# A change to a kernel

A Trainium2 kernel in raw Bass. Each change is traced through the code before it is run; then its result is given, and at the end why.

## The inputs

The reference program's inputs, by name, type and shape:

~~~text
x: float32 [8, 256, 256]
ctx_512: float32 [8, 1601, 64]
L0_xattn_Wq: float32 [2048, 256]
L0_xattn_w_kc_q: float32 [16, 128, 192]
L0_xattn_w_kc_kv: float32 [16, 128, 64]
L0_xattn_W_qr: float32 [16, 192, 64]
L0_xattn_W_kr: float32 [16, 64, 64]
L0_xattn_Wo: float32 [256, 2048]
L0_ffn_W_r: float32 [256, 1]
L0_ffn_b_r: float32 [1]
L0_ffn_W1: float32 [256, 1024]
L0_ffn_b1: float32 [1024]
L0_ffn_W2: float32 [1024, 256]
L0_ffn_b2: float32 [256]
L0_ffn_position_ids: int32 [4, 512]
L0_ffn_cache_position: int32 [512]
L1_xattn_Wq: float32 [256, 256]
L1_xattn_Wkv_expand: float32 [512, 64]
L1_xattn_Wout: float32 [256, 256]
L1_ffn_Wg: float32 [256, 8]
L1_ffn_W1: float32 [8, 256, 352]
L1_ffn_W3: float32 [8, 256, 352]
L1_ffn_W2: float32 [8, 352, 256]
L1_ffn_sw1: float32 [256, 352]
L1_ffn_sw3: float32 [256, 352]
L1_ffn_sw2: float32 [352, 256]
~~~

## The kernel

This version passes the check below. Parts that the changes do not touch are left out, as marked.

~~~python
from contextlib import ExitStack
import numpy as np
import concourse.bass as bass
from concourse import mybir
ALU = mybir.AluOpType
ACT = mybir.ActivationFunctionType
F32 = mybir.dt.float32
F16 = mybir.dt.float16
BF16 = mybir.dt.bfloat16
U32 = mybir.dt.uint32
I32 = mybir.dt.int32
AX = mybir.AxisListType
P = 128
BF_NP = mybir.dt.np(BF16)
B, S, D = 8, 256, 256
L = 1601
# ... lines 17 to 19 left out
H0, K0, DC, DCQ, R0 = 16, 128, 64, 192, 64
LT = -(-L // P)
LLAST = L - (LT - 1) * P
HALF = DCQ // 2
EPS = 1e-5
NP0 = H0 // 2
# ... lines 26 to 32 stand in the diff
SHIFT_MUL = 1.0 / (SHIFT_ONE * SHIFT_ROWS)
# ... lines 34 to 53 left out
    link(nc.vector.scalar_tensor_tensor(out=tmp, in0=var, scalar=EPS, in1=tmp, op0=ALU.add, op1=ALU.mult))
    link(nc.vector.tensor_scalar(tmp, tmp, -0.5, 1.5, ALU.mult, ALU.add))
    link(nc.vector.tensor_tensor(rstd, rstd, tmp, ALU.mult))
def phase_prepare(nc, ctx, t, keep):
    def sb(name, shape, dt=F32):
        return ctx.enter_context(nc.sbuf_tensor(name, shape, dt))
    def sem(name):
        return new_semaphore(nc, name)
# ... lines 62 to 65 left out
    wA = w2p[:, :, 0:8 * P].rearrange("p g (t a k) -> p g t a k", t=2, k=P)
    wR = w2p[:, :, 8 * P:12 * P].rearrange("p g (t a k) -> p g t a k", t=2, k=REM)
    wqr = sb("a_wqr", [HALF, H0, 2, R0])
# ... lines 69 to 73 left out
    w2 = sb("a_w2", [P, H0, DK * DCQ])
# ... lines 75 to 80 stand in the diff
    sink = sb("a_sink", [P, LT, DC])
# ... lines 82 to 88 left out
    m_scale = sb("a_m_scale", [P, H0])
# ... lines 90 to 108 left out
    chain = sem("a_chain")
# ... lines 110 to 116 stand in the diff
    amax_ready, aall_ready = sem("amax_ready"), sem("aall_ready")
# ... lines 118 to 122 left out
    def pieces(h, part):
        g, rows = h // 2, w2[:, h, :].rearrange("p (a k) -> p a k", k=HALF)
# ... lines 125 to 128 left out
    with nc.Block() as block:
        @block.sync
        def _(sp):
# ... lines 132 to 163 left out
            sp.dma_start(keep["ident16"][:], t["ident16"]).then_inc(keep["in_ident16"], 16)
            sp.dma_start(keep["tabA"][:], t["tabA"]).then_inc(keep["in_tab"], 16)
            sp.dma_start(keep["tabB"][:], t["tabB"]).then_inc(keep["in_tab"], 16)
            sp.wait_ge(mzero_ready, 1)
            sp.dma_start(t["m_scr"].rearrange("g p c -> p g c"),
                         mzero.unsqueeze(1).broadcast_to([P, NP0, PQ])).then_inc(m_cleared, 16)
            sp.wait_ge(xl_done, 1)
            for i, part in enumerate((xh, xl)):
                sp.dma_start(keep["xb"][:, i], part[:, :, 0:S]).then_inc(keep["in_xb"], 16)
            sp.wait_ge(w_high, 3)
            sp.wait_ge(w_low, 3)
            sp.dma_start(keep["w2s"][:, 0:4 * P], wqk[:, 0:4 * P]).then_inc(keep["in_wA"], 16)
            sp.dma_start(keep["w2s"][:, 4 * P:6 * P], wqk[:, 4 * P:6 * P]).then_inc(keep["in_wR"], 16)
            sp.wait_ge(w_high, 3 * NP0)
            sp.wait_ge(w_low, 3 * NP0)
# ... lines 179 to 196 stand in the diff
        @block.gpsimd
        def _(pool):
# ... lines 199 to 202 left out
            for b in range(POOL_TURNS):
                pool.wait_ge(in_k[b], 32)
                if b >= 1:
                    pool.wait_ge(roped, b)
# ... lines 207 to 214 left out
                nc.gpsimd.tensor_tensor(kv[:, b], kv[:, b], r[:], ALU.add).then_inc(roped, 1)
            pool.wait_ge(roped, POOL_TURNS)
# ... lines 217 to 222 stand in the diff
                if h % 4 == 0:
# ... lines 224 to 300 left out
        def _(act):
# ... lines 302 to 336 left out
            for g in range(N_M):
# ... lines 338 to 345 left out
                nc.scalar.activation(m[:, 2 * g:2 * g + 2, :, :].rearrange("p h e d -> p (h e d)"),
                                     psD[n % 4][0:HALF, 0:4 * DC], ACT.Copy).then_inc(m_done, 1)
            for g in range(H0 // 2):
                n = A_WOT + g
                act.wait_ge(a_full, n + 1)
                nc.scalar.activation(woT[:, 2 * g:2 * g + 2, :].rearrange("k h e -> k (h e)"),
                                     psA[n % 4][:, :], ACT.Copy).then_inc(a_done, 1)
# ... lines 353 to 356 left out
            for g in range(N_VO):
                n = D_VO + g
                act.wait_ge(d_full, n + 1)
# ... lines 360 to 365 stand in the diff
            def link(ins):
                count[0] += 1
                ins.then_inc(chain, 1)
                dve.wait_ge(chain, count[0])
# ... lines 370 to 373 left out
            def x_low(g):
                n = D_XT + g
                dve.wait_ge(xh_done, g + 1)
                nc.vector.tensor_tensor(xl[:, :, 256 * g:256 * (g + 1)],
                                        psD[n % 4][:].rearrange("p (c s) -> p c s", c=DK),
                                        xh[:, :, 256 * g:256 * (g + 1)], ALU.subtract).then_inc(xl_done, 1)
# ... lines 380 to 437 left out
            dve.wait_ge(bound_ready, 1)
# ... lines 439 to 448 stand in the diff
                turn_context(b)
# ... lines 450 to 454 left out
def scale_heads(compute, keep, b, s):
    rows = keep["acc"][b % 2][:, s]
# ... lines 457 to 459 left out
def phase_attention0(nc, ctx, t, keep):
    def sb(name, shape, dt=F32):
        return ctx.enter_context(nc.sbuf_tensor(name, shape, dt))
    def sem(name):
        return new_semaphore(nc, name)
    QL = L // 4
    CHUNKS = [(0, QL), (QL, QL), (2 * QL, QL), (3 * QL, L - 3 * QL)]
    PASSES = 2 * len(CHUNKS)
    SPARE = L - 3 * QL
    AHEAD = 4
    V, KK1, xh, xl = keep["V"], keep["KK1"], keep["xh"], keep["xl"]
    kk1 = sb("c_kk1", [P, L], F16)
    kk2 = sb("c_kk2", [P, L], F16)
    kkm = sb("c_kkm", [P, L], F16)
    vb = sb("c_vb", [P, LT, 2 * DC + 1], F16)
    ident16 = keep["ident16"]
    kv, kscale = keep["kv"], keep["kscale"]
    tabA, tabB, w2s, ms, xb = (keep[name] for name in ("tabA", "tabB", "w2s", "ms", "xb"))
    in_tab, in_wA, in_wR, in_m, in_xb = (keep[name] for name in ("in_tab", "in_wA", "in_wR", "in_m", "in_xb"))
# ... lines 479 to 485 stand in the diff
    rest = [sb(f"c_rest{i}", [P, 4 * S if i < 3 else S], F16) for i in range(4)]
    exp_scale = [sb(f"c_exp_scale{i}", [P, 1]) for i in range(AHEAD)]
    mxp = sb("c_mxp", [P, ST, len(CHUNKS)])
    mrow = sb("c_mcol", [P, P], F16)
# ... lines 490 to 492 left out
    psS = [ctx.enter_context(nc.psum_tensor(f"c_psS{i}", [P, 1024], F32)) for i in range(2)]
    psM = ctx.enter_context(nc.psum_tensor("c_psM", [P, 2, 512], F32))
# ... lines 495 to 500 stand in the diff
    mx = psM[:, 1, SPARE + P // 2:SPARE + P // 2 + ST]
# ... lines 502 to 507 stand in the diff
    s_full, exp_done = sem("s_full"), sem("exp_done")
# ... lines 509 to 512 left out
    zeroed, filled = sem("c_zeroed"), sem("kk2_filled")
# ... lines 514 to 519 left out
    N = B * H0
    GROUPS = [(0, 4), (4, 8), (8, 12), (12, 13)]
# ... lines 522 to 524 left out
        for i, part in enumerate((xh, xl)):
            queue.dma_start(xb[:, i], part[:, :, bass.ds(b * S, S)]).then_inc(in_xb, 16)
    def refill_maxima(queue, b, c):
        c0, w = CHUNKS[c]
        queue.dma_start(kkm[:, c0:c0 + w], KK1[:, bass.ds(b * L + c0, w)]).then_inc(in_kkm[c], 16)
    def refill_scores(queue, b, g):
        c0, c1 = GROUPS[g][0] * P, min(GROUPS[g][1] * P, L)
        for part, rows in ((kk1, slice(0, P)), (kk2, slice(DC, P))):
            queue.dma_start(part[rows, c0:c1], KK1[rows, bass.ds(b * L + c0, c1 - c0)]).then_inc(in_kk[g], 16)
# ... lines 534 to 537 left out
    with nc.Block() as block:
        @block.sync
        def _(sp):
            def load_wA(p):
                sp.dma_start(w2s[:, 0:4 * P], t["w2_scr"][p % NP0, :, 0:4 * P]).then_inc(in_wA, 16)
            def load_wR(p):
# ... lines 544 to 549 stand in the diff
            sp.wait_ge(k1_done, 2)
            for c in range(2, len(CHUNKS)):
                refill_maxima(sp, 0, c)
            for p in range(2):
                sp.wait_ge(qA_full, p + 1)
                load_wA(p + 1)
                sp.wait_ge(qR_full, p + 1)
                load_wR(p + 1)
                sp.wait_ge(qk_full, p + 1)
                load_m(p + 1)
                if p == 0:
                    for g in range(4):
                        refill_scores(sp, 0, g)
                    sp.wait_ge(v_low, 1)
# ... lines 564 to 569 stand in the diff
            def step(n, p, u, last=None, x=None):
                if last is not None and u == 3:
                    sp.wait_ge(s_full, 4 * n + 3)
                    refill_scores(sp, last, 2)
# ... lines 574 to 586 stand in the diff
                if last is not None and u == 2:
                    sp.wait_ge(s_full, 4 * (n + 1) + 1)
                    refill_scores(sp, last, 0)
                if last is not None and u == 3:
# ... lines 591 to 593 left out
                    refill_values(sp, last, 1)
# ... lines 595 to 603 stand in the diff
                if last is not None and u == 2:
                    sp.wait_ge(s_full, 4 * (n + 1) + 2)
                    refill_scores(sp, last, 1)
                if last is not None and u == 3:
                    sp.wait_ge(pv_done, 4 * n + 7)
# ... lines 609 to 614 stand in the diff
                if last is not None and u == 3:
                    sp.wait_ge(pv_done, 4 * n + 8)
                    refill_values(sp, last, 3)
            def batch_steps(b, following):
                def four(j, last=None, x=None):
                    for u in range(AHEAD):
                        step(b * H0 + j * AHEAD + u, b * NP0 + j * (AHEAD // 2) + (AHEAD + u) // 2, u, last, x)
                with sp.Fori(0, H0 // AHEAD - 2) as j:
# ... lines 623 to 634 left out
            sp.wait_ge(summed, 2 * N + 2)
# ... lines 636 to 642 stand in the diff
                sp.wait_ge(in_v[g], 16 * (B + 1))
# ... lines 644 to 646 left out
            sp.wait_ge(in_m, 16 * (N // 2 + 3))
        @block.tensor
        def _(pe):
            def q_rows(out, weights, maxima_of=None):
                for c in range(DK):
                    for i, (w, x) in enumerate(((0, 0), (0, 1), (1, 0))):
                        if maxima_of is not None and c == DK - 1 and i == 2:
                            pe.wait_ge(mcol_done, 2 * maxima_of + 2)
# ... lines 655 to 679 stand in the diff
                if k == 0:
                    pe.wait_ge(qh_done, 4 * p + 4)
                if k == 1 and not (isinstance(n, int) and n == 0):
                    pe.wait_ge(shift_done, n)
                if not (isinstance(n, int) and n == 0 and k < ST):
                    pe.wait_ge(mx_done, PASSES * n + k - 1)
                c0, w = CHUNKS[c]
                pe.matmul(psM[:, st, 0:w], q1[slot][:, st * P:(st + 1) * P], kkm[:, c0:c0 + w],
# ... lines 688 to 690 left out
            def scores(n, g, slot, part=None):
# ... lines 692 to 695 left out
                for k in range(k0, k1):
                    one, i = divmod(k, hi - lo)
                    src, mov = ((kk1, q1), (kk2, q2))[one]
# ... lines 699 to 704 left out
            def values(n, g, part=None):
# ... lines 706 to 712 left out
                for i in range(lo + t0, lo + t1):
                    r = P if i < LT - 1 else LLAST
                    for st in range(ST):
                        c0 = (i - lo) * S + st * P
# ... lines 717 to 724 left out
            def turn_keys(n):
# ... lines 726 to 729 left out
                for i in range(lo, hi):
                    r = P if i < LT - 1 else LLAST
                    mm = pe.transpose(psK[n % 4][:, (i - lo) * P:(i - lo) * P + r], V[0:r, b, i, 0:2 * DC],
# ... lines 733 to 755 stand in the diff
            turn_keys(7)
# ... lines 757 to 777 left out
            pe.wait_ge(k1_done, 14)
# ... lines 779 to 792 stand in the diff
                    p = (AHEAD // 2) * j + (AHEAD + u) // 2
                    p2 = (AHEAD // 2) * j + (u + 2) // 2
# ... lines 795 to 807 stand in the diff
                    values(n, 0, (2, 4))
# ... lines 809 to 811 left out
                    scores(n + 1, 0, s1, (4, 8))
# ... lines 813 to 822 stand in the diff
                    scores(n + 1, 1, s1, (6, 8))
# ... lines 824 to 838 stand in the diff
                    rows, other = slice(u * DC, (u + 1) * DC), slice((1 - u) * DC, (2 - u) * DC)
                    nc.scalar.activation(q1[slot + u][other, :], q1[slot + u][rows, :], ACT.Copy).then_inc(qh_done, 1)
            def shift_copy(n, slot):
                act.wait_ge(shift_full, n + 1)
                for st in range(ST):
                    last = nc.scalar.activation(q2[slot][0:2 * SHIFT_ROWS, st * P:(st + 1) * P],
                                                shiftT[st * 2 * SHIFT_ROWS:(st + 1) * 2 * SHIFT_ROWS, :], ACT.Copy)
                last.then_inc(shift_done, 1)
            def exp(n, g, slot):
                lo, hi = GROUPS[g]
                r = P if hi < LT else LLAST
                w = (hi - lo) * S
                act.wait_ge(s_full, 4 * n + g + 1)
                act.wait_ge(in_kk[(g + 2) % 4], 32 * ((n + (g + 2) // 4) // H0) + 32)
                act.wait_ge(pv_done, 4 * n + g + 1)
                nc.scalar.activation(prob[g][0:r, 0:w], psS[g % 2][0:r, 0:w], ACT.Exp, bias=keep["ln1024"][0:r, :],
                                     scale=exp_scale[slot][0:r, :]).then_inc(exp_done, 1)
# ... lines 856 to 858 left out
            def keys_copy(n):
# ... lines 860 to 862 left out
                nc.scalar.activation(KK1[:, b * L + lo * P:b * L + lo * P + w], psK[n % 4][:, 0:w],
                                     ACT.Copy).then_inc(k1_done, 1)
# ... lines 865 to 867 left out
                v_top(b)
# ... lines 869 to 875 stand in the diff
            v_top(5)
            keys_copy(4)
            keys_copy(5)
# ... lines 879 to 904 stand in the diff
                    nc.scalar.activation(acc[u % 2][:].rearrange("p s w -> p (s w)"), psV[:, 0:ST * W],
# ... lines 906 to 924 stand in the diff
                for e in range(2):
                    rows, other = slice(e * REM, (e + 1) * REM), slice((1 - e) * REM, (2 - e) * REM)
                    nc.vector.tensor_tensor(ropeB[other, 2, :], psQ[rows, 0:S], tabB[rows, 2 * S:3 * S],
                                            ALU.mult).then_inc(turnR, 1)
            def cos_second(p):
                dve.wait_ge(turnR, 3 * p + 2)
# ... lines 931 to 943 stand in the diff
                if st == 0:
                    dve.wait_ge(in_kkm[(c + 1) % len(CHUNKS)],
                                16 * ((n + (c + 1) // len(CHUNKS)) // H0) + 16)
                nc.vector.tensor_reduce(mxp[:, st, c:c + 1], psM[:, st, 0:CHUNKS[c][1]], AX.X,
                                        ALU.max).then_inc(mx_done, 1)
            def scale_of(n, slot):
                nc.vector.tensor_scalar(exp_scale[slot][:], keep["qk_scale"][:, bass.ds(head(n), 1)], 1.0, None,
                                        ALU.mult).then_inc(mx_joined, 1)
            def join(n):
# ... lines 953 to 961 left out
                nc.vector.scalar_tensor_tensor(out=mcol[:, :, SHIFT_ROWS:2 * SHIFT_ROWS], in0=m,
                                               scalar=-SHIFT_MUL, in1=mcol[:, :, 0:SHIFT_ROWS],
                                               op0=ALU.mult, op1=ALU.subtract).then_inc(mcol_done, 1)
            def v_rest(b):
                dve.wait_ge(v_high, b + 1)
                nc.vector.scalar_tensor_tensor(out=V[:, b, :, 0:DC], in0=kv[:, b], scalar=kscale[:, 0:1],
                                               in1=V[:, b, :, DC:2 * DC], op0=ALU.mult,
                                               op1=ALU.subtract).then_inc(v_low, 1)
            for slot in range(AHEAD):
                nc.vector.memset(q2[slot][2 * SHIFT_ROWS:DC, :], 0.0).then_inc(zeroed, 1)
            nc.vector.memset(mrow[:, ST * 2 * SHIFT_ROWS:P], 0.0).then_inc(zeroed, 1)
# ... lines 973 to 980 stand in the diff
            cos_second(0)
            add_second(0)
# ... lines 983 to 985 left out
# ... lines 986 to 993 stand in the diff
            v_rest(5)
            reduce_max(0, 4)
            reduce_max(0, 5)
            v_rest(6)
            reduce_max(0, 6)
            reduce_max(0, 7)
# ... lines 1000 to 1005 left out
# ... lines 1006 to 1011 stand in the diff
                    n = AHEAD * j + u
# ... lines 1013 to 1032 stand in the diff
                    reduce_max(n + 2, 7)
# ... lines 1034 to 1041 left out
        def _(pool):
            def rest_of(n, g):
# ... lines 1044 to 1046 left out
                pool.wait_ge(in_v[g], 16 * (n // H0) + 16)
# ... lines 1048 to 1053 stand in the diff
                                        ALU.add).then_inc(summed, 1)
# ... lines 1055 to 1058 left out
            pool.wait_ge(filled, 2)
# ... lines 1060 to 1065 stand in the diff
            with pool.Fori(0, N // AHEAD) as j:
                for u in range(AHEAD):
                    n = AHEAD * j + u
                    rest_of(n, 1)
# ... lines 1070 to 1075 stand in the diff
    POOL_TILES = 3
    def __init__(self, nc, ctx, keep, x, xn, xT, tag, banks):
        def sb(name, shape, dt=F32):
            return ctx.enter_context(nc.sbuf_tensor(tag + name, shape, dt))
        def sem(name):
            return new_semaphore(nc, tag + name)
# ... lines 1082 to 1100 left out
    def vector(self, dve):
        nc = self.nc
        count = [0]
        def link(ins):
            count[0] += 1
            ins.then_inc(self.chain, 1)
            dve.wait_ge(self.chain, count[0])
# ... lines 1108 to 1148 left out
FT = DFF // P
# ... lines 1150 to 1153 left out
def phase_project0_ffn0(nc, ctx, t, keep, ahead, x, xn):
    def sb(name, shape, dt=F32):
        return ctx.enter_context(nc.sbuf_tensor("e_" + name, shape, dt))
    def sem(name):
        return new_semaphore(nc, "e_" + name)
# ... lines 1159 to 1165 left out
    raw, wcol, count = sb("raw", [P, NT]), sb("wcol", [P, NT]), sb("count", [P, NT])
# ... lines 1167 to 1177 left out
    w2 = sb("w2", [P, FT, D])
    sel = sb("sel", [P, NT])
    selb = sb("selb", [P, NT], BF16)
    slot = sb("slot", [P, NT])
# ... lines 1182 to 1252 left out
            def link(ins):
                dve.wait_ge(chain, mark(ins))
# ... lines 1255 to 1506 left out
def phase_qkv1(nc, ctx, keep, ahead, x, xn, xT, qT, kT, v):
    def sb(name, shape, dt=F32):
        return ctx.enter_context(nc.sbuf_tensor("f_" + name, shape, dt))
    def sem(name):
        return new_semaphore(nc, "f_" + name)
# ... lines 1512 to 1671 left out
def phase_attention1(nc, ctx, t, keep, ahead, early, last, x, xn, xT, qT, kT, v):
    def sb(name, shape, dt=F32):
        return ctx.enter_context(nc.sbuf_tensor("g_" + name, shape, dt))
    def sem(name):
        return new_semaphore(nc, "g_" + name)
# ... lines 1677 to 1687 left out
    psS = [ctx.enter_context(nc.psum_tensor(f"g_psS{i}", [P, 1024], F32)) for i in range(2)]
# ... lines 1689 to 1693 left out
    s_full = sem("s_full")
# ... lines 1695 to 1718 left out
    with nc.Block() as block:
# ... lines 1720 to 1747 left out
        def _(pool):
# ... lines 1749 to 1752 left out
            def rows_of(b):
                pool.wait_ge(seeded, b + 1)
                count = [0]
                def link(ins):
                    count[0] += 1
                    ins.then_inc(pool_rounds, 1)
                    pool.wait_ge(pool_rounds, 4 * ROUNDS * b + count[0])
# ... lines 1760 to 1779 left out
        def _(pe):
            def scores(b, k, u):
                js, w, st = unit(k)
                hh = k // 3
                slot = psS[k % 2]
# ... lines 1785 to 1788 left out
                for i in range(2):
                    rows = slice(i * 64, (i + 1) * 64)
# ... lines 1791 to 1928 left out
        def _(dve):
# ... lines 1930 to 1954 left out
            def add(b):
                dve.wait_ge(p_full, b + 1)
                rows = x[:, bass.ds(b * ST, ST), :]
# ... lines 1958 to 2013 left out
RW = D + 2
FT1 = [(0, 128), (128, 128), (256, 96)]
def phase_moe(nc, ctx, t, keep, early, last, x, rows, xT):
    def sb(name, shape, dt=F32):
        return ctx.enter_context(nc.sbuf_tensor("m_" + name, shape, dt))
    def sem(name):
        return new_semaphore(nc, "m_" + name)
    FTN = len(FT1)
# ... lines 2022 to 2026 left out
    w2 = [sb(f"w2_{i}", [P, FTN, D]) for i in range(2)]
# ... lines 2028 to 2044 left out
    slot = sb("slot", [P, NT])
# ... lines 2046 to 2048 left out
    psH = [ctx.enter_context(nc.psum_tensor(f"m_psH{i}", [P, 512], F32)) for i in range(4)]
# ... lines 2050 to 2076 left out
    with nc.Block() as block:
# ... lines 2078 to 2131 left out
        def _(pe):
            def hidden(n, a1, a3, moving, part):
                for f in part:
                    f0, fw = FT1[f]
                    slot = psH[f]
# ... lines 2137 to 2284 left out
        def _(dve):
            count = [0]
            def link(ins):
                count[0] += 1
                ins.then_inc(chain, 1)
                dve.wait_ge(chain, count[0])
# ... lines 2291 to 2436 left out
def build(nc, t):
    LIVE.clear()
    with ExitStack() as whole:
        def sb(ctx, name, shape, dt=F32):
            return ctx.enter_context(nc.sbuf_tensor(name, shape, dt))
# ... lines 2442 to 2451 left out
        keep = {
# ... lines 2453 to 2460 left out
            "in_ident": new_semaphore(nc, "in_ident"),
# ... lines 2462 to 2468 stand in the diff
            "kv": kv.rearrange("p (b t d) -> p b t d", b=B, t=LT),
            "xh": sb(layer0, "xh", [P, DK, B * S], F16),
            "xl": sb(layer0, "xl", [P, DK, B * S], F16),
        }
        keep["wvo_made"] = sb(layer0, "wvo_made", [P, H0 // 2, D])
        keep["tabA"] = sb(layer0, "c_tabA", [P, 3 * S])
        keep["tabB"] = sb(layer0, "c_tabB", [P, 3 * S])
        keep["w2s"] = sb(layer0, "c_w2s", [P, DK * PQ])
        keep["ms"] = sb(layer0, "c_ms", [P, 3, P])
# ... lines 2478 to 2486 left out
        rows = sb(whole, "xn_rows", [P, NT, RW])
# ... lines 2488 to 2560 left out
~~~

## The check

Each version is built for the chip and then run in the instruction-level simulator with its race detector on. The run must end, and the outputs must be finite and agree with the reference within bounds. A version can fail by a data race, a semaphore race, a deadlock, NaN or inf, wrong values, a read of memory that it has not written, or a refusal by the build. The simulator fills memory that was never written with NaN and refuses most reads of bytes that still belong to an earlier tile.

## Change 1, to the kernel above

~~~diff
--- before.py
+++ after.py
@@ -26,7 +26,8 @@
 PQ = 3 * P
 REM = HALF - (P - HALF)
 QK_TOP = 2.0 ** 14
-W_TOP = 2.0 ** 12
+W_TOP = 2.0 ** 10
+M_UP = 2.0 ** 8
 TURN_GROWTH = 1.4143
 SHIFT_ONE = 2.0 ** 15
 SHIFT_ROWS = 16
@@ -75,6 +76,8 @@
     rT = sb("a_rT", [R0, H0, DCQ + DC])
     m = sb("a_m", [HALF, H0, 2, DC])
     wvo = keep["wvo_made"]
+    m2 = w2[:].rearrange("p h c -> p (h c)")[0:HALF, 0:H0 * 2 * DC].bitcast(F16).rearrange(
+        "p (t h e d) -> p t h e d", t=2, h=H0, e=2)
     mzero = wvo[:].rearrange("p g d -> p (g d)")[:, 0:PQ]
     rot = [sb(f"a_rot{i}", [P, LT, DC]) for i in range(2)]
     cosk = sb("a_cosk", [P, LT, DC])
@@ -110,7 +113,8 @@
     consts, agg_done = sem("a_consts"), sem("a_agg_done")
     var_ready, root_ready, xln_ready = sem("var_ready"), sem("root_ready"), sem("xln_ready")
     norms_ready, b2_ready, bound_ready = sem("norms_ready"), sem("b2_ready"), sem("bound_ready")
-    m_scaled, m_stored, stored = sem("m_scaled"), sem("m_stored"), sem("a_stored")
+    m_scaled, m_high, m_low = sem("m_scaled"), sem("m_high"), sem("m_low")
+    m_stored, stored = keep["m_stored"], sem("a_stored")
     mzero_ready, m_cleared = sem("mzero_ready"), sem("m_cleared")
     wnorm_ready = sem("wnorm_ready")
     kv_zeroed, rotated, kv_turned, roped = sem("kv_zeroed"), sem("rotated"), sem("kv_turned"), sem("roped")
@@ -179,18 +183,18 @@
             sp.dma_start(t["w2_scr"].rearrange("g p c -> p g c"),
                          wqk[:, 0:H0 * DK * DCQ].rearrange("p (g c) -> p g c", g=NP0)).then_inc(stored, 16)
             sp.wait_ge(m_cleared, 16)
-            sp.wait_ge(m_scaled, 1)
-            mp = m[:].rearrange("p (g u) e d -> p g u e d", u=2)
+            mp = m2.rearrange("p t (g u) e d -> p t g u e d", u=2)
+            scr = t["m_scr"].bitcast(F16)
             for e in range(2):
-                c0 = e * P
-                sp.dma_start(t["m_scr"][:, 0:HALF, c0:c0 + DC].rearrange("g p d -> p g d"),
-                             mp[:, :, 0, e, :]).then_inc(m_stored, 16)
-                sp.dma_start(t["m_scr"][:, HALF:P, c0 + DC:c0 + 2 * DC].rearrange("g p d -> p g d"),
-                             mp[0:P - HALF, :, 1, e, :]).then_inc(m_stored, 16)
-                sp.dma_start(t["m_scr"][:, e * REM:(e + 1) * REM, 2 * P + DC:PQ].rearrange("g p d -> p g d"),
-                             mp[P - HALF:HALF, :, 1, e, :]).then_inc(m_stored, 16)
-            sp.wait_ge(m_stored, 16 * 6)
-            sp.dma_start(keep["ms"][:], t["m_scr"][0].rearrange("p (a b) -> p a b", a=3)).then_inc(keep["in_m"], 16)
+                for part, ready in ((0, m_high), (1, m_low)):
+                    sp.wait_ge(ready, e + 1)
+                    c0, c2 = (2 * e + part) * P, (4 + part) * P
+                    sp.dma_start(scr[:, 0:HALF, c0:c0 + DC].rearrange("g p d -> p g d"),
+                                 mp[:, part, :, 0, e, :]).then_inc(m_stored, 16)
+                    sp.dma_start(scr[:, HALF:P, c0 + DC:c0 + 2 * DC].rearrange("g p d -> p g d"),
+                                 mp[0:P - HALF, part, :, 1, e, :]).then_inc(m_stored, 16)
+                    sp.dma_start(scr[:, e * REM:(e + 1) * REM, c2 + DC:c2 + 2 * DC].rearrange("g p d -> p g d"),
+                                 mp[P - HALF:HALF, part, :, 1, e, :]).then_inc(m_stored, 16)
             sp.wait_ge(keep["in_wA"], 16)
             sp.wait_ge(keep["in_wR"], 16)
             sp.wait_ge(stored, 16)
@@ -217,6 +221,10 @@
             pool.wait_ge(amax_ready, B)
             nc.gpsimd.partition_all_reduce(aall[:], amax[:], P, bass.bass_isa.ReduceOp.max
                                            ).then_inc(aall_ready, 1)
+            for e in range(2):
+                pool.wait_ge(m_high, e + 1)
+                nc.gpsimd.tensor_tensor(m2[:, 1, :, e, :], m[:, :, e, :], m2[:, 0, :, e, :],
+                                        ALU.subtract).then_inc(m_low, 1)
         @block.tensor
         def _(pe):
             for h in range(H0):
@@ -360,6 +368,9 @@
                 nc.scalar.activation(wvo[:, 2 * g:2 * g + 2, :].rearrange("p g e -> p (g e)"),
                                      psD[n % 4][:, :], ACT.Copy).then_inc(vo_done, 1)
             nc.scalar.activation(warm[:], eps[:], ACT.Exp)
+            for e in range(2):
+                act.wait_ge(m_scaled, e + 1)
+                nc.scalar.activation(m2[:, 0, :, e, :], m[:, :, e, :], ACT.Copy).then_inc(m_high, 1)
         @block.vector
         def _(dve):
             count = [0]
@@ -439,10 +450,11 @@
             link(nc.vector.reciprocal(bound[:], bound[:]))
             link(nc.vector.tensor_scalar(keep["qscale"][:], bound[:], QK_TOP, None, ALU.mult))
             link(nc.vector.tensor_tensor(m_scale[:], keep["qscale"][:], w_norm[:], ALU.mult))
-            link(nc.vector.tensor_scalar(m_scale[:], m_scale[:], 1.0 / W_TOP, None, ALU.mult))
-            nc.vector.tensor_tensor(
-                m[:], m[:], m_scale[0:HALF, :].unsqueeze(2).unsqueeze(3).broadcast_to([HALF, H0, 2, DC]),
-                ALU.mult).then_inc(m_scaled, 1)
+            link(nc.vector.tensor_scalar(m_scale[:], m_scale[:], M_UP / W_TOP, None, ALU.mult))
+            for e in range(2):
+                nc.vector.tensor_tensor(
+                    m[:, :, e, :], m[:, :, e, :], m_scale[0:HALF, :].unsqueeze(2).broadcast_to([HALF, H0, DC]),
+                    ALU.mult).then_inc(m_scaled, 1)
             link(nc.vector.tensor_scalar(keep["qk_scale"][:], keep["qscale"][:], kscale[:, 0:1], None, ALU.mult))
             link(nc.vector.reciprocal(keep["qk_scale"][:], keep["qk_scale"][:]))
             for b in range(POOL_TURNS + 1, B):
@@ -479,7 +491,11 @@
     wA = w2s[:, 0:4 * P].bitcast(F16).rearrange("p (t c e k) -> p t c e k", t=2, c=DK, e=2)
     wR = w2s[:, 4 * P:6 * P].bitcast(F16).rearrange("p (t c k) -> p t c k", t=2, c=DK)
     ropeB = sb("c_ropeB", [P, 3, S])
+    ropeA = sb("c_ropeA", [P, 2 * S])
     roped = sb("c_roped", [P, 3, S])
+    ropedH = sb("c_ropedH", [P, 3, S], F16)
+    ropedL = sb("c_ropedL", [P, 3, S], F16)
+    msp = ms[:].rearrange("p a b -> p (a b)").bitcast(F16).rearrange("p (e t k) -> p e t k", e=3, t=2)
     q1 = [sb(f"c_q1_{i}", [P, S], F16) for i in range(AHEAD)]
     q2 = [sb(f"c_q2_{i}", [P, S], F16) for i in range(AHEAD)]
     prob = [sb(f"c_prob{i}", [P, 4 * S if i < 3 else S]) for i in range(4)]
@@ -495,6 +511,7 @@
     psQ = ctx.enter_context(nc.psum_tensor("c_psQ", [P, 512], F32))
     psV = ctx.enter_context(nc.psum_tensor("c_psV", [P, 512], F32))
     psK = [psS[i // 2][:, (i % 2) * 512:(i % 2 + 1) * 512].bitcast(F16) for i in range(4)]
+    ahead_q = psS[1][:, S:3 * S]
     FIRST = 7
     KEYS = [(b, lo, hi) for b in range(B) for lo, hi in ((0, FIRST), (FIRST, LT))]
     shiftT = psM[:, 1, SPARE:SPARE + P // 2].bitcast(F16)
@@ -502,6 +519,7 @@
     qA_full, qR_full, qk_full = sem("qA_full"), sem("qR_full"), sem("qk_full")
     turnA, turnR = sem("turnA"), sem("turnR")
     ropedA, ropedR = sem("ropedA"), sem("ropedR")
+    rh_done, rl_done = sem("rh_done"), sem("rl_done")
     qh_done, ql_done = sem("qh_done"), sem("ql_done")
     mx_full, mx_done, mx_joined, mcol_done = sem("mx_full"), sem("mx_done"), sem("mx_joined"), sem("mcol_done")
     shift_full, shift_done = sem("shift_full"), sem("shift_done")
@@ -544,6 +562,8 @@
                 sp.dma_start(w2s[:, 4 * P:6 * P], t["w2_scr"][p % NP0, :, 4 * P:6 * P]).then_inc(in_wR, 16)
             def load_m(p):
                 sp.dma_start(ms[:], t["m_scr"][p % NP0].rearrange("p (a b) -> p a b", a=3)).then_inc(in_m, 16)
+            sp.wait_ge(keep["m_stored"], 16 * 12)
+            load_m(0)
             sp.wait_ge(k1_done, 1)
             for c in range(2):
                 refill_maxima(sp, 0, c)
@@ -564,6 +584,8 @@
                     sp.wait_ge(v_ones, B)
                     for g in range(4):
                         refill_values(sp, 0, g)
+            sp.wait_ge(qA_full, 3)
+            load_wA(3)
             sp.wait_ge(v_low, B)
             sp.wait_ge(k1_done, 2 * B)
             sp.sem_inc(sent[0], 16)
@@ -574,13 +596,13 @@
                     sp.wait_ge(s_full, 4 * n + 4)
                     refill_scores(sp, last, 3)
                 if u % 2 == 0:
-                    sp.wait_ge(qA_full, p + 1)
-                    load_wA(p + 1)
-                else:
                     sp.wait_ge(qR_full, p + 1)
                     load_wR(p + 1)
-                    if x is not None and u == 3:
+                    if x is not None and u == 2:
                         refill_x(sp, x)
+                else:
+                    sp.wait_ge(qA_full, p + 2)
+                    load_wA(p + 2)
                 if last is not None and u == 1:
                     sp.wait_ge(mx_full, PASSES * (n + 2) + 2)
                     refill_maxima(sp, last, 0)
@@ -595,9 +617,6 @@
                 if last is not None and u == 1:
                     sp.wait_ge(mx_full, PASSES * (n + 2) + 4)
                     refill_maxima(sp, last, 1)
-                if u % 2 == 1:
-                    sp.wait_ge(qk_full, p + 1)
-                    load_m(p + 1)
                 if last is not None and u == 1:
                     sp.wait_ge(mx_full, PASSES * (n + 2) + 6)
                     refill_maxima(sp, last, 2)
@@ -609,6 +628,9 @@
                     refill_values(sp, last, 2)
                 sp.wait_ge(summed, 2 * n + 2)
                 sp.dma_start(t["acc_scr"][n], acc[(u + 1) % 2][:, :, DC:2 * DC]).then_inc(sent[(u + 1) % 2], 16)
+                if u % 2 == 0:
+                    sp.wait_ge(qk_full, p + 1)
+                    load_m(p + 1)
                 if last is not None and u == 1:
                     sp.wait_ge(mx_full, PASSES * (n + 2) + 8)
                     refill_maxima(sp, last, 3)
@@ -636,7 +658,7 @@
             sp.dma_start(t["acc_scr"][N], acc[1][:, :, DC:2 * DC]).then_inc(sent[1], 16)
             for u in range(2):
                 sp.wait_ge(sent[u], 16 + 16 * (N // 2))
-            sp.wait_ge(in_wA, 16 * (N // 2 + 3))
+            sp.wait_ge(in_wA, 16 * (N // 2 + 4))
             sp.wait_ge(in_wR, 16 * (N // 2 + 3))
             for g in range(4):
                 sp.wait_ge(in_kk[g], 32 * (B + 1))
@@ -655,25 +677,33 @@
                         mm = pe.matmul(out, weights[:, w, c], xb[:, x, c, :],
                                        start=(c == 0 and i == 0), stop=(c == DK - 1 and i == 2))
                 return mm
-            def q_first(p, e, maxima_of=None):
+            def q_first(p, e, out, maxima_of=None):
                 if e == 0:
                     pe.wait_ge(in_xb, 32 * (p // NP0) + 32)
                     pe.wait_ge(in_wA, 16 * (p + 1))
-                    if not isinstance(p, int) or p > 0:
-                        pe.wait_ge(ql_done, 2 * p)
-                        pe.wait_ge(qh_done, 4 * p - 2)
-                mm = q_rows(psQ[:, e * S:(e + 1) * S], wA[:, :, :, e], maxima_of)
+                mm = q_rows(out[:, e * S:(e + 1) * S], wA[:, :, :, e], maxima_of)
                 if e == 1:
                     mm.then_inc(qA_full, 1)
             def q_second(p, maxima_of=None):
                 pe.wait_ge(in_wR, 16 * (p + 1))
-                pe.wait_ge(ropedA, p + 1)
+                pe.wait_ge(turnA, 3 * p + 3)
+                if not isinstance(p, int) or p > 0:
+                    pe.wait_ge(ropedR, p)
                 q_rows(psQ[:, 0:S], wR, maxima_of).then_inc(qR_full, 1)
-            def q_lat(p):
-                pe.wait_ge(ropedR, p + 1)
+            def q_lat_high(p):
+                pe.wait_ge(rh_done, 2 * p + 2)
                 pe.wait_ge(in_m, 16 * (p + 1))
+                if not isinstance(p, int) or p > 0:
+                    pe.wait_ge(ql_done, 2 * p)
                 for e in range(3):
-                    mm = pe.matmul(psQ[:, S:2 * S], ms[:, e, :], roped[:, e, :], start=(e == 0), stop=(e == 2))
+                    for part in range(2):
+                        pe.matmul(psQ[:, S:2 * S], msp[:, e, part, :], ropedH[:, e, :],
+                                  start=(e == 0 and part == 0), stop=False, skip_group_check=True)
+            def q_lat_low(p):
+                pe.wait_ge(rl_done, 2 * p + 2)
+                for e in range(3):
+                    mm = pe.matmul(psQ[:, S:2 * S], msp[:, e, 0, :], ropedL[:, e, :],
+                                   start=False, stop=(e == 2), skip_group_check=True)
                 mm.then_inc(qk_full, 1)
             def maxima(n, p, k, slot):
                 c, st = divmod(k, ST)
@@ -733,23 +763,26 @@
                                       ident16[0:r, 0:r])
                 mm.then_inc(kt_full, 1)
             pe.sem_inc(pv_done, 4)
-            q_first(0, 0)
-            q_first(0, 1)
+            q_first(0, 0, psQ)
+            q_first(0, 1, psQ)
             pe.wait_ge(keep["in_ident16"], 16)
             turn_keys(0)
             turn_keys(1)
             q_second(0)
             turn_keys(2)
             turn_keys(3)
-            q_lat(0)
+            q_lat_high(0)
+            q_lat_low(0)
             turn_keys(4)
             turn_keys(5)
             for c in range(len(CHUNKS)):
                 pe.wait_ge(in_kkm[c], 16)
             maxima(0, 0, 0, 0)
             maxima(0, 0, 1, 0)
-            q_first(1, 0)
-            q_first(1, 1)
+            pe.wait_ge(ql_done, 2)
+            pe.wait_ge(ropedR, 1)
+            q_first(1, 0, psQ)
+            q_first(1, 1, psQ)
             maxima(0, 0, 2, 0)
             turn_keys(6)
             maxima(0, 0, 3, 0)
@@ -779,14 +812,18 @@
             scores(0, 0, 0)
             maxima(1, 0, 2, 1)
             maxima(1, 0, 3, 1)
-            q_lat(1)
+            q_first(2, 0, psV)
+            q_first(2, 1, psV)
+            q_lat_high(1)
             maxima(1, 0, 4, 1)
             pe.wait_ge(k1_done, 16)
             scores(0, 1, 0)
+            q_lat_low(1)
             maxima(1, 0, 5, 1)
             maxima(1, 0, 6, 1)
             maxima(1, 0, 7, 1)
             scores(0, 2, 0, (0, 6))
+            pe.wait_ge(turnA, 9)
             with pe.Fori(0, N // AHEAD) as j:
                 for u in range(AHEAD):
                     n = AHEAD * j + u
@@ -795,13 +832,13 @@
                     s1, s2 = (u + 1) % AHEAD, (u + 2) % AHEAD
                     scores(n, 2, u, (6, 8))
                     scores(n, 3, u)
+                    if u % 2 == 1:
+                        q_first(p + 1, 0, ahead_q)
                     values(n, 0, (0, 1))
-                    if u % 2 == 0:
-                        q_first(p, 0)
                     maxima(n + 2, p2, 0, s2)
                     values(n, 0, (1, 2))
-                    if u % 2 == 0:
-                        q_first(p, 1, maxima_of=n + 1)
+                    if u % 2 == 1:
+                        q_first(p + 1, 1, ahead_q, maxima_of=n + 1)
                     else:
                         q_second(p, maxima_of=n + 1)
                     shift(n + 1)
@@ -813,10 +850,10 @@
                     maxima(n + 2, p2, 2, s2)
                     values(n, 1, (2, 4))
                     maxima(n + 2, p2, 3, s2)
+                    if u % 2 == 1:
+                        pe.wait_ge(turnA, 3 * p + 6)
                     scores(n + 1, 1, s1, (0, 2))
                     values(n, 2, (0, 1))
-                    if u % 2 == 1:
-                        q_lat(p)
                     maxima(n + 2, p2, 4, s2)
                     scores(n + 1, 1, s1, (2, 6))
                     maxima(n + 2, p2, 5, s2)
@@ -824,15 +861,27 @@
                     values(n, 2, (1, 4))
                     maxima(n + 2, p2, 6, s2)
                     values(n, 3)
+                    if u % 2 == 0:
+                        q_lat_high(p)
                     scores(n + 1, 2, s1, (0, 6))
+                    if u % 2 == 0:
+                        q_lat_low(p)
                     maxima(n + 2, p2, 7, s2)
         @block.scalar
         def _(act):
-            def q_high(p, slot):
+            def rope_high(p, blocks, ready):
+                act.wait_ge(ready, p + 1)
+                if not isinstance(p, int) or p > 0:
+                    act.wait_ge(qk_full, p)
+                nc.scalar.activation(ropedH[:, blocks, :], roped[:, blocks, :], ACT.Copy).then_inc(rh_done, 1)
+            def q_high(p, slot, after=None):
                 act.wait_ge(qk_full, p + 1)
+                if after is not None:
+                    act.wait_ge(s_full, 4 * after + 4)
                 for u in range(2):
                     rows = slice(u * DC, (u + 1) * DC)
-                    nc.scalar.activation(q1[slot + u][rows, :], psQ[rows, S:2 * S], ACT.Copy).then_inc(qh_done, 1)
+                    nc.scalar.activation(q1[slot + u][rows, :], psQ[rows, S:2 * S], ACT.Copy,
+                                         scale=1.0 / M_UP).then_inc(qh_done, 1)
             def q_other(p, slot):
                 act.wait_ge(qh_done, 4 * p + 2)
                 for u in range(2):
@@ -869,7 +918,9 @@
             keys_copy(0)
             keys_copy(1)
             v_top(4)
+            rope_high(0, slice(0, 2), ropedA)
             keys_copy(2)
+            rope_high(0, slice(2, 3), ropedR)
             keys_copy(3)
             q_high(0, 0)
             q_other(0, 0)
@@ -879,26 +930,33 @@
             v_top(6)
             keys_copy(6)
             v_top(7)
+            rope_high(1, slice(0, 2), ropedA)
             for n in range(7, 13):
                 keys_copy(n)
             keys_copy(13)
             shift_copy(0, 0)
             keys_copy(14)
             keys_copy(15)
+            rope_high(1, slice(2, 3), ropedR)
             exp(0, 0, 0)
+            exp(0, 1, 0)
             q_high(1, 2)
-            exp(0, 1, 0)
+            q_other(1, 2)
             with act.Fori(0, N // AHEAD) as j:
                 for u in range(AHEAD):
                     n = AHEAD * j + u
-                    if u % 2 == 0:
-                        q_other((AHEAD // 2) * j + (u + 2) // 2, (u + 2) % AHEAD)
+                    p = (AHEAD // 2) * j + (AHEAD + u) // 2
                     exp(n, 2, u)
+                    if u % 2 == 1:
+                        q_high(p, u - 1, after=n)
                     shift_copy(n + 1, (u + 1) % AHEAD)
                     exp(n, 3, u)
                     exp(n + 1, 0, (u + 1) % AHEAD)
                     if u % 2 == 1:
-                        q_high((AHEAD // 2) * j + (AHEAD + u) // 2, u - 1)
+                        q_other(p, u - 1)
+                    else:
+                        rope_high(p, slice(0, 2), ropedA)
+                        rope_high(p, slice(2, 3), ropedR)
                     exp(n + 1, 1, (u + 1) % AHEAD)
                     act.wait_ge(pv_done, 4 * n + 8)
                     act.wait_ge(sent[u % 2], 16 * (2 * j + u // 2) + 16)
@@ -906,19 +964,18 @@
                                          ACT.Copy).then_inc(pv_drained, 1)
         @block.vector
         def _(dve):
-            def turn_first(p):
+            def turn_first(p, src):
                 dve.wait_ge(qA_full, p + 1)
-                if not isinstance(p, int) or p > 0:
-                    dve.wait_ge(qk_full, p)
                 for e in range(2):
-                    nc.vector.tensor_tensor(ropeB[:, 1 - e, :], psQ[:, e * S:(e + 1) * S],
+                    nc.vector.tensor_tensor(ropeB[:, 1 - e, :], src[:, e * S:(e + 1) * S],
                                             tabB[:, e * S:(e + 1) * S], ALU.mult).then_inc(turnA, 1)
-            def cos_first(p):
-                dve.wait_ge(turnA, 3 * p + 2)
-                nc.vector.tensor_tensor(psQ[:], psQ[:], tabA[:, 0:2 * S], ALU.mult).then_inc(turnA, 1)
+            def cos_first(src):
+                nc.vector.tensor_tensor(ropeA[:], src[:, 0:2 * S], tabA[:, 0:2 * S], ALU.mult).then_inc(turnA, 1)
             def add_first(p):
                 dve.wait_ge(turnA, 3 * p + 3)
-                nc.vector.tensor_tensor(roped[:, 0:2, :].rearrange("p e s -> p (e s)"), psQ[:],
+                if not isinstance(p, int) or p > 0:
+                    dve.wait_ge(rl_done, 2 * p - 1)
+                nc.vector.tensor_tensor(roped[:, 0:2, :].rearrange("p e s -> p (e s)"), ropeA[:],
                                         ropeB[:, 0:2, :].rearrange("p e s -> p (e s)"), ALU.add).then_inc(ropedA, 1)
             def turn_second(p):
                 dve.wait_ge(qR_full, p + 1)
@@ -931,13 +988,16 @@
                 nc.vector.tensor_tensor(psQ[:, 0:S], psQ[:, 0:S], tabA[:, 2 * S:3 * S], ALU.mult).then_inc(turnR, 1)
             def add_second(p):
                 dve.wait_ge(turnR, 3 * p + 3)
+                if not isinstance(p, int) or p > 0:
+                    dve.wait_ge(rl_done, 2 * p)
                 nc.vector.tensor_tensor(roped[:, 2, :], psQ[:, 0:S], ropeB[:, 2, :], ALU.add).then_inc(ropedR, 1)
             def q_low(p, slot):
                 dve.wait_ge(qh_done, 4 * p + 2)
                 for u in range(2):
                     rows = slice(u * DC, (u + 1) * DC)
-                    nc.vector.tensor_tensor(q2[slot + u][DC:P, :], psQ[rows, S:2 * S], q1[slot + u][rows, :],
-                                            ALU.subtract).then_inc(ql_done, 1)
+                    nc.vector.scalar_tensor_tensor(out=q2[slot + u][DC:P, :], in0=psQ[rows, S:2 * S],
+                                                   scalar=1.0 / M_UP, in1=q1[slot + u][rows, :],
+                                                   op0=ALU.mult, op1=ALU.subtract).then_inc(ql_done, 1)
             def reduce_max(n, k):
                 c, st = divmod(k, ST)
                 dve.wait_ge(mx_full, PASSES * n + k + 1)
@@ -973,8 +1033,8 @@
             v_rest(0)
             dve.wait_ge(zeroed, AHEAD + 1)
             dve.wait_ge(in_tab, 32)
-            turn_first(0)
-            cos_first(0)
+            turn_first(0, psQ)
+            cos_first(psQ)
             add_first(0)
             v_rest(1)
             turn_second(0)
@@ -986,8 +1046,8 @@
             q_low(0, 0)
             reduce_max(0, 0)
             reduce_max(0, 1)
-            turn_first(1)
-            cos_first(1)
+            turn_first(1, psQ)
+            cos_first(psQ)
             add_first(1)
             reduce_max(0, 2)
             reduce_max(0, 3)
@@ -1006,6 +1066,9 @@
             add_second(1)
             for k in range(PASSES):
                 reduce_max(1, k)
+                if k == 5:
+                    turn_first(2, psV)
+                    cos_first(psV)
             q_low(1, 2)
             with dve.Fori(0, N // AHEAD) as j:
                 for u in range(AHEAD):
@@ -1013,20 +1076,21 @@
                     p = (AHEAD // 2) * j + (AHEAD + u) // 2
                     join(n + 1)
                     reduce_max(n + 2, 0)
-                    if u % 2 == 0:
-                        turn_first(p)
-                        cos_first(p)
+                    if u % 2 == 1:
+                        turn_first(p + 1, ahead_q)
+                        cos_first(ahead_q)
                     else:
                         turn_second(p)
                         cos_second(p)
                     reduce_max(n + 2, 1)
-                    if u % 2 == 1:
-                        add_second(p)
-                    for k in range(2, 6):
-                        reduce_max(n + 2, k)
                     if u % 2 == 0:
                         add_first(p)
-                    else:
+                    reduce_max(n + 2, 2)
+                    if u % 2 == 0:
+                        add_second(p)
+                    for k in range(3, 6):
+                        reduce_max(n + 2, k)
+                    if u % 2 == 1:
                         q_low(p, u - 1)
                     reduce_max(n + 2, 6)
                     scale_of(n + 2, (u + 2) % AHEAD)
@@ -1048,6 +1112,12 @@
                 high = prob[g][:].bitcast(BF16).rearrange("p (c t) -> p c t", t=2)[:, :, 1]
                 nc.gpsimd.tensor_tensor(rest[g][0:r, 0:w], prob[g][0:r, 0:w], high[0:r, 0:w],
                                         ALU.subtract).then_inc(rest_done, 1)
+            def rope_low(p, blocks, count):
+                pool.wait_ge(rh_done, 2 * p + count)
+                if not isinstance(p, int) or p > 0:
+                    pool.wait_ge(qk_full, p)
+                nc.gpsimd.tensor_tensor(ropedL[:, blocks, :], roped[:, blocks, :], ropedH[:, blocks, :],
+                                        ALU.subtract).then_inc(rl_done, 1)
             def total(n, i):
                 pool.wait_ge(pv_drained, n + 1)
                 nc.gpsimd.tensor_tensor(acc[i][:, :, DC:2 * DC], acc[i][:, :, DC:2 * DC], acc[i][:, :, 0:DC],
@@ -1060,6 +1130,9 @@
             for b in range(B):
                 nc.gpsimd.memset(V[:, b, :, 2 * DC:2 * DC + 1], 1.0).then_inc(v_ones, 1)
             nc.gpsimd.memset(acc[1][:], 0.0).then_inc(acc_zeroed, 1)
+            for p in range(2):
+                rope_low(p, slice(0, 2), 1)
+                rope_low(p, slice(2, 3), 2)
             rest_of(0, 0)
             pool.wait_ge(acc_zeroed, 1)
             pool.wait_ge(v_low, B)
@@ -1070,6 +1143,10 @@
                     rest_of(n, 2)
                     rest_of(n, 3)
                     total(n, (u + 1) % 2)
+                    if u % 2 == 0:
+                        p = (AHEAD // 2) * j + (AHEAD + u) // 2
+                        rope_low(p, slice(0, 2), 1)
+                        rope_low(p, slice(2, 3), 2)
                     rest_of(n + 1, 0)
             total(N, 1)
 class Norm:
@@ -2462,7 +2539,7 @@
             "cs_ready": new_semaphore(nc, "cs_ready"),
             "in_wvo": new_semaphore(nc, "in_wvo"),
             **{name: new_semaphore(nc, name) for name in ("in_tab", "in_wA", "in_wR", "in_m", "in_xb",
-                                                            "in_ident16")},
+                                                            "in_ident16", "m_stored")},
             "kscale": sb(layer0, "kscale", [P, 1]),
             "ln1024": sb(layer0, "ln1024", [P, 1]),
             "ident16": sb(layer0, "ident16_sb", [P, P], F16),
~~~

### Trace

1. Hunks in diff order.
- Constants: `W_TOP` 2^12 to 2^10; `M_UP` 2^8.
- Prepare: `m2`, an F16 view over `a_w2`; semaphores `m_high`, `m_low`; `m_stored` moves into `keep`.
- SP of prepare: twelve stores to `m_scr`; the `m_stored` wait and first `ms` load leave. Pool, ACT and DVE make `m2` per `e`.
- Attention: `ropeA`, `ropedH`, `ropedL`, `msp`, and `ahead_q = psS[1][:, S:3 * S]`; semaphores `rh_done`, `rl_done`.
- SP: `load_m(0)`, an extra `load_wA(3)`, swapped parities, final `in_wA` count.
- PE: `q_first` takes an output; `q_lat` splits into high and low, with new positions in prologue and loop.
- ACT: `rope_high`, scaled `q_high`. DVE: `ropeA`, scaled `q_low`, new order. Pool: `rope_low`.

2. Shapes. `m2` takes 16·2·64 = 2048 fp32 columns of 6144, thus 4096 fp16 = 2·16·2·64. `scr` has 768 fp16 columns; offsets `(2 * e + part) * P` give 0, 128, 256, 384, and `c2` gives 512, 640. `msp` splits `(e t k)` as 3·2·128, the same layout. Zeros stored by `m_cleared` are also fp16 zeros. Shapes agree.

3. Scale. `m_scale` rises by 2^10, weights fall by 2^2, so the latent product rises by 2^8. `scale=1.0 / M_UP` in `q_high` and `scalar=1.0 / M_UP` in `q_low` take it back. High·high, low·high and high·low are summed; only low·low is dropped. No value error appears.

4. Counts. `m_stored`: 2·2·3 = 12, wait 192. `in_m`: `load_m(0)`, two prologue loads, 64 in the loop: 67 = N//2+3. `in_wA`: 1+2+1+64 = 68 = N//2+4. At j=0, u=1, p=2: SP waits `qA_full` 4 and loads index 4; PE has used index 3 by then. `refill_x` at u=2 follows `qR_full` p+1, the last reader of the old batch, and `q_first(p+1)` at u=3 waits `in_xb`. These close.

5. Lifetime of `m2`. The SP of prepare no longer waits for stores that read `a_w2`; the wait is `sp.wait_ge(keep["m_stored"], 16 * 12)` in the next phase. Do new tiles overlie it? `prob` and `rest` are written after `qk_full`, which needs `in_m`, which needs that wait. Early writers without it include DVE (`ropeB`, `q2`, the memset of `mrow`) and ACT/Pool. The allocation addresses rest partly on omitted lines, so overlap is neither shown nor excluded.

6. Deadlock around `rope_*`, first trip, u=0, p=2. DVE does `turn_second(2)`, `add_first(2)` (wait `rl_done` 3, from prologue Pool), `add_second(2)` (wait 4). ACT runs `rope_high(2)` after `exp(1, 0)`, giving `rh_done` 6. PE `q_lat_high(2)` waits 6 and `ql_done` 4. Pool reaches `rope_low(2)` after `total(0)`, which needs ACT's drain after `exp(1, 1)`; those scores were issued earlier. `q_lat_low(2)` then proceeds. SP needs only `qR_full`, `summed` and `qk_full`. No cycle shows. `ropedH` is rewritten only after `qk_full` p.

7. `q1`/`q2` reuse. `q_high(p, u - 1, after=n)` writes slots u-1 and u. Its wait `s_full` 4n+4 means `scores(n, 3)` has finished. `q_low` follows `qh_done` 4p+2. Closed.

8. `ahead_q`: columns 256:512 lie in the first bank of `psS[1]`, 512:768 in the second. `scores(n, 3)` fills 0:256 of the first. Can ACT's `exp(n, 3)` read while `q_first(p + 1, 0, ahead_q)` writes that bank? ACT first runs `shift_copy(n + 1)`, waiting `shift_full` n+2; PE issues that shift after both `q_first` halves, and matmuls complete in order. PE against ACT is closed. `scores(n+1, 1)` waits `turnA` 3p+6, so PE against DVE is closed as well.

9. DVE against ACT in that bank. `turn_first(p + 1, ahead_q)` waits `qA_full` only and reads 256:512; `cos_first` reads it again. `exp(n, 3)` reads 0:256 after two small shift copies. At u=1, n=1 nothing lets `turnA` gate `exp(1, 3)` or `exp_done` gate `turn_first`. The Trainium skill's PSUM page counts a ScalarE read against a VectorE read of one bank and quadrant as a collision, disjoint columns included. DVE's three reads of 256, 256 and 512 columns start right after the last `q_first` matmul, so overlap is likely. This opens a bank conflict, if the check counts read pairs.

10. `psQ` after the lost wait. Formerly `q_first` waited `ql_done` 2p; now, apart from the prologue's wait before `q_first(1)`, only `q_lat_high` does. Is `q_second(p)` writing 0:256 ordered after `q_low(p-1)` reading 256:512? Middle trip: `maxima(n + 2, p2, 0, s2)` waits `mx_done` 8(n+2)-1, the reduction k=6 of n+1, which DVE issues after `q_low`. Closed there, DVE being FIFO.
First trip: `q_low(1, 2)` stands after `reduce_max(1, 7)`, the 16th count, but `maxima(2, 1, 0)` waits only 15. `q_second(2)` waits `in_wR`, `turnA` 9 and `ropedR` 2, all earlier than `q_low(1)`; `mcol_done` holds only its last matmul. The printed lines leave PE write against DVE read of one bank unordered; the omitted starts of `values` and `scores` may add a wait.

11. Prologue banks. `q_first(2, ·, psV)` is read by DVE, and `pe.wait_ge(turnA, 9)` precedes the first `values`. `q_first(1)` waits `ql_done` 2 and `ropedR` 1. `q_lat_high(1)` and `q_lat_low(1)` are separated only by matmuls to other banks, so the open sum survives. Closed.

12. Weighing. Counts, scales and waits across engines hold. Two bank overlaps remain: step 9, recurring every odd u, and step 10, once; step 5 adds an unproven lifetime question. All are races rather than hangs or value errors. The forecast is a bank conflict, with doubt because different bytes are touched and one pair only reads.

Verdict before the run: it fails with a data race (chance of passing: 46 in 100).

### Result

The version failed with a data race.

~~~text
RaceCondition: Single-core race (core 0)
WRITE(c_q2_0) without proper synchronization with prior op READ(a_w2) that updates m_stored to 16, but this WRITE only waited on m_stored >= 0. The prior op is SDMA packets on HWDGE queue of SP (qSPDynamicHW) engines 0,1,2,3,4,5,6,7,8,9,10,11,12,13,14,15 (#42 on engine 0).
Prior Instruction I-103 :  SP DMACopy wait:S[m_high]>=1 out=[dt.float16@m_scr_set:[[768, 96], [98304, 8], [1, 64]]] in=[dt.float16@a_w2_set:[[12288, 96], [256, 8], [1, 64]]] queue=qSPDynamicHW mode=Copy oob_is_err=True cce_op=AluOpType.bypass single_packet=False ant_dge_precooked=True  update:S[m_stored]+=16
Current Instruction I-2861 : DVE Memset out=[dt.uint32@c_q2_0_set+4096:[[128, 32], [1, 128]]] mode=Const constant=0  update:S[c_zeroed]++1
~~~

## Trying a fix

Step 5 found this. I-103 is the first `m_high` store, reading `a_w2` and bringing `m_stored` to 16; I-2861 zeroes `c_q2_0` having waited for none. The prepare phase must drain all 192 before it ends, which covers every later tile over `a_w2`, whichever engine writes it.

~~~diff
--- before.py
+++ after.py
@@ -198,4 +198,5 @@
             sp.wait_ge(keep["in_wA"], 16)
             sp.wait_ge(keep["in_wR"], 16)
+            sp.wait_ge(m_stored, 16 * 12)
             sp.wait_ge(stored, 16)
         @block.gpsimd
~~~

Twelve stores give 192, so the end of the first block follows every read of `m2`, as it already follows `stored`. The later wait before `load_m(0)` becomes redundant and the count stays right. No store depends on the next phase, so no deadlock arises. The remaining risk is a fault hidden so far: the bank overlaps of steps 9 and 10 are untouched, and the check may count them. Chance of passing: 66 in 100.

The patched version failed with a data race.

~~~text
PsumBankConflict: PSUM bank conflict (core 0): PE WRITE(c_psQ) and the earlier DVE READ(c_psQ) both use PSUM bank 6, partitions 0-31, and nothing orders them: the earlier instruction is DVE instruction #183 and engine PE is only synchronized with DVE instructions through #181. Two engines may not access one 2048-byte PSUM bank within the same 32-partition quadrant at the same time, reads included and whether or not their bytes overlap (here partitions 0-63 on DVE and 0-127 on PE): the bank is one single-ported RAM per partition and the hardware does not arbitrate. On trn2 the NEFF runs to completion and NRT reports TRAINIUM_NC_ERROR_TYPE_PSUM_COLLISION (NRT_EXEC_COMPLETED_WITH_ERR, code 1004), a colliding read can return corrupted data and a colliding Activation or DVE write is mostly dropped; measured for every pairing of a PE write, an Activation read or write and a DVE read or write in one block, clean across quadrants and across banks. Order the two with a semaphore wait, or put them on different banks. (neuron-cc's scheduler fences such pairs, in a pass concourse does not run; T
~~~

### A second try, on top of the first

The first fault is gone; one it hid now shows, step 10's. The DVE side has partitions 0-63, so #183 is the first read of `q_low(1, 2)`, #182 `reduce_max(1, 7)`, #181 `reduce_max(1, 6)`. The PE knows only #181: `maxima(2, 1, 0)` waits `mx_done` 15. `q_second(2)` then writes `psQ` columns 0:256, beside the 256:512 that `q_low` reads. The change removed `q_first`'s wait for `ql_done` 2p; `q_second` must supply it. The message also says that reads count, which makes step 9 the same slip: at odd u `exp(n, 3, u)` reads `psS[1]` 0:256 while `turn_first` and `cos_first` read `ahead_q` in that bank. ACT must wait for `turnA` 3p+6. ACT is the side to wait, because `shift_full` already puts it behind both `q_first` halves.

~~~diff
--- before.py
+++ after.py
@@ -691,4 +691,5 @@
                 if not isinstance(p, int) or p > 0:
                     pe.wait_ge(ropedR, p)
+                    pe.wait_ge(ql_done, 2 * p)
                 q_rows(psQ[:, 0:S], wR, maxima_of).then_inc(qR_full, 1)
             def q_lat_high(p):
@@ -952,4 +953,6 @@
                         q_high(p, u - 1, after=n)
                     shift_copy(n + 1, (u + 1) % AHEAD)
+                    if u % 2 == 1:
+                        act.wait_ge(turnA, 3 * p + 6)
                     exp(n, 3, u)
                     exp(n + 1, 0, (u + 1) % AHEAD)
~~~

`ql_done` 2p is the end of `q_low(p - 1)`, which the DVE issues before anything that needs `q_second(p)`, so no cycle arises; for p=1 the count is 2, already met. `turnA` 3p+6 needs only `join(n + 1)`, one reduction and `qA_full`, none of which depends on `exp(n, 3)`. Every `psQ` and `ahead_q` pair on printed lines is then ordered. A further hidden fault on omitted lines remains the main risk. Chance of passing: 80 in 100.

The patched version passed the check.

The pass shows that the three added waits together satisfy the check; the patched version was not run on a chip. They cure both reported faults. The `turnA` wait follows step 9 and was not tested alone. Given up are the stores' overlap with the next phase, on the first trip that of `q_second(2)` with `q_low(1, 2)` and, at odd u, that of `exp(n, 3)` with the rope products. A DVE wait on `exp_done` 4n+6 was another place for step 9, so "ACT must wait" is too strong, as is "prepare phase must drain": a DVE wait before the memset would also order the reported pair. "`q_second` must supply it" is too strong as well: one PE wait for `ql_done` 4 just before the loop would also order the reported `psQ` pair.

## Why change 1 failed

The deciding rule for the first fault is from the Trainium skill's DMA page: only the full completion count says that a transfer is done. Before the change, `sp.wait_ge(m_stored, 16 * 6)` stood inside prepare, so the reads had ended before the phase did. A chip could be harmed too: a store could pick up the memset's zeros and put them in `m_scr` (not run).

The second fault rests on the Trainium skill's PSUM page: two engines may not use one bank and quadrant at the same time, even at different columns and even if both only read. Before the change, `q_first(p)` waited for `ql_done` 2p ahead of `q_second(p)` on the PE, which kept the old `q_low` apart from the new writes. In the loop, no DVE read of `psS[1]` ran beside `exp(n, 3)`.

The trace in hindsight. The forecast of a data race was right, but the first message named SBUF bytes, not a PSUM bank. Step 5 came close: it listed DVE's `q2` as an early writer without the wait, then left the overlap open on omitted allocations, so the first try's "Step 5 found this" says too much. Step 12's "waits across engines hold" is false: nothing ordered the `q2` memset after the stores. Step 6 is wrong in one detail, which decided nothing: `total(0)` does not need the drain after `exp(1, 1)`. That drain writes `acc[0]`, while `total(0)` adds within `acc[1]`; and since `total(N, 1)` waits for N+1 drains and the loop gives only N, the first count must come from a left-out line ahead of the loop.

The second run bore out step 10, on the first trip and with the count of 15 that it gave, so the bank conflict that step 12 chose was real and hidden behind the first fault. Step 9's doubt whether the check counts read pairs is answered by the second message, "reads included"; no run reported that pair itself.

To carry over. When DMAs read a buffer that is freed at the end of a phase, check that every later write of its bytes is ordered after their full completion count, whether by a wait before the phase ends or by waits that order each writer; a wait on one queue of the next phase does not hold back the other engines that write the reused bytes. When a wait moves to a later step of an engine, check every access, by bank and quadrant in PSUM, that it used to precede.
